# A change to a kernel

A Trainium2 kernel in raw Bass. Each change is traced through the code before it is run; then its result is given, and at the end why.

## The inputs

From the reference program:

~~~python
kernel_name = 'mk_perceiver_d2_seqx_r4_3bd6bf'
~~~

The reference program's inputs, by name, type and shape:

~~~text
x: float32 [1, 128, 256]
ctx_1024: float32 [1, 12544, 256]
mask_BxS2_bk0: bool [1, 12544]
L0_xattn_Wq: float32 [256, 1024]
L0_xattn_Wkv: float32 [256, 2048]
L0_xattn_Wo: float32 [1024, 256]
L0_xattn_bo: float32 [256]
L0_attn_alpha: float32 []
L0_attn_Wq: float32 [256, 256]
L0_attn_bq: float32 [256]
L0_attn_Wk: float32 [256, 256]
L0_attn_bk: float32 [256]
L0_attn_Wv: float32 [256, 256]
L0_attn_bv: float32 [256]
L0_attn_W_o: float32 [16, 16, 16]
L0_attn_Wfc: float32 [256, 256]
L0_attn_bfc: float32 [256]
L0_ffn_Wg: float32 [256, 8]
L0_ffn_bg: float32 [8]
L0_ffn_W1: float32 [8, 256, 512]
L0_ffn_b1: float32 [8, 512]
L0_ffn_W2: float32 [8, 512, 256]
L0_ffn_b2: float32 [8, 256]
L1_xattn_W: float32 [256, 256]
L1_xattn_b: float32 [256]
L1_attn_W_xproj: float32 [256, 96]
L1_attn_W_dt: float32 [64, 256]
L1_attn_b_dt: float32 [256]
L1_attn_A_log: float32 [256, 16]
L1_attn_D: float32 [256]
L1_ffn_gate_w: float32 [32, 256]
L1_ffn_gate_bias: float32 [32]
L1_ffn_expert_gate: float32 [32, 128, 256]
L1_ffn_expert_up: float32 [32, 128, 256]
L1_ffn_expert_down: float32 [32, 256, 128]
L1_ffn_shared_gate: float32 [256, 256]
L1_ffn_shared_up: float32 [256, 256]
L1_ffn_shared_down: float32 [256, 256]
~~~

## The kernel

This version passes the check below. Parts that the changes do not touch are left out, as marked.

~~~python
from contextlib import ExitStack
import concourse.bass as bass
from concourse import mybir
F32 = mybir.dt.float32
F32R = mybir.dt.float32r
BF16 = mybir.dt.bfloat16
I32 = mybir.dt.int32
U8 = mybir.dt.uint8
ALU = mybir.AluOpType
ACT = mybir.ActivationFunctionType
AX_X = mybir.AxisListType.X
P = 128
D = 256
KT = D // P
EPS = 1e-5
BIG = 1e30
NT = 7
CK = NT * P
HK = CK // 2
H0, DH0 = 16, 64
H1, DH1 = 16, 16
HPT = P // DH1
# ... lines 23 to 25 left out
EA = E1 + NS1
GR, TG, TE = 4, 2, 8
NST, DTR = 16, 64
def build(nc, t, out, stop=9):
    with ExitStack() as top:
        def sb(name, shape, dt=F32, ctx=top):
            return ctx.enter_context(nc.sbuf_tensor(name, shape, dt))
        ps = top.enter_context(nc.psum_tensor("ps", [P, 8, 512], F32))
        named = {}
        def sem(name):
            if name not in named:
                named[name] = top.enter_context(nc.semaphore(name))
            return named[name]
        count = {}
        def link(eng, ins, name):
            count[name] = count.get(name, 0) + 1
            ins.then_inc(sem(name), 1)
            eng.wait_ge(sem(name), count[name])
        v = {}
        def keep(name, shape, dt=F32):
            v[name] = sb(name, shape, dt)
            return v[name]
# ... lines 48 to 94 left out
        def norm_scalar(act, n):
            act.wait_ge(sem("var_ready"), n + 1)
            nc.scalar.activation(sd[:, :], vare[:, :], ACT.Sqrt).then_inc(sem("sd_ready"), 1)
        def norm_tensor(pe, n):
            pe.wait_ge(sem("xn_ready"), n + 1)
            for k in range(KT):
                mm = nc.tensor.transpose(ps[:, 7, k * P:(k + 1) * P], xn[:, k * P:(k + 1) * P], ident[:, :])
            mm.then_inc(sem("xn_turned"), 1)
            pe.wait_ge(sem("xnT_ready"), n + 1)
# ... lines 104 to 121 left out
            v["wd"] = sb("wd", [P, EA, D], F32, experts)
# ... lines 123 to 127 left out
def finish(nc, sem, res, out, stages):
    with nc.Block() as block:
        @block.sync
        def _(sp):
            if stages < 6:
                for n, c in (("mix1_in", 32), ("w1_in", 16), ("w2_in", 16), ("b1_in", 16), ("router0_in", 48), ("late_in", 16 * 6), ("wx_in", 32), ("wd_in", 16 * (stages > 4))):
                    if c:
                        sp.wait_ge(sem(n), c)
            sp.wait_ge(sem("res_ready"), stages)
            sp.dma_start(out[:, :], res[:, :]).then_inc(sem("out_stored"), 16)
            sp.wait_ge(sem("out_stored"), 16)
def by_pair(x):
    return x[:, :, :].rearrange("p (m s) q -> p m s q", s=2)
def q_ps(ps):
    return ps[:, 0:2, :].rearrange("p b (m q) -> p (b m) q", q=P)
def stage_context(nc, t, sb, sem, link, ps, norms, v):
# ... lines 144 to 149 left out
    PIECES = H0
    FIRST = 6
    SCALE = DH0 ** -0.5
    W = H0 * DH0
    with ExitStack() as keep:
        U = sb("U", [P, H0, D], F32, keep)
        den = sb("den", [P, H0], F32, keep)
        with ExitStack() as loop:
# ... lines 158 to 160 left out
            qh = sb("qh", [P, H0, P], F32R, loop)
            ql = sb("ql", [P, H0, P], F32R, loop)
            K = sb("K", [P, H0, CK], F32R, loop)
# ... lines 164 to 183 left out
            UT = raw[:, 0:2 * D].rearrange("p (s k q) -> p s k q", s=2, k=KT)
            oT = raw[:, 2 * D:2 * D + H0 // 2 * P].rearrange("p (m q) -> p m q", q=P)
            S = [ps[:, 2 * i:2 * i + 2, 0:HK] for i in range(2)]
            pT_ps = ps[:, 4:6, :].rearrange("p b n -> p (b n)")[:, 0:CK]
            O = ps[:, 6, 0:D]
            halves = (slice(0, DH0), slice(DH0, P))
            def piece_bank(g, first):
                return 4 + g % 4 if first else 7
            def piece_of(g, s):
                return 2 * (g // 2) + s, slice((g % 2) * HK, (g % 2 + 1) * HK)
            with nc.Block() as block:
# ... lines 195 to 212 left out
                    def nought(x):
                        return v["zero"][:, 0:1].unsqueeze(2).broadcast_to([P, x.shape[1], x.shape[2]])
                    def split(raw, hi, lo, ready, n):
                        nc.gpsimd.tensor_tensor(hi[:, :, :], raw[:, :, :], nought(raw), ALU.add).then_inc(sem("split_hi"), 1)
                        pool.wait_ge(sem("split_hi"), n)
                        nc.gpsimd.tensor_tensor(lo[:, :, :], raw[:, :, :], hi[:, :, :].bitcast(F32),
                                                ALU.subtract).then_inc(sem(ready), 1)
# ... lines 220 to 261 left out
                def _(act):
# ... lines 263 to 275 left out
                    def high_parts(g, first=False):
                        for s in range(2):
                            h, cols = piece_of(g, s)
                            nc.scalar.copy(K[halves[s], h, cols], ps[halves[s], piece_bank(g, first), 0:HK]).then_inc(
                                sem("kh_ready"), 1)
                    def exp_step(u):
                        par, h, b = (u // H0) % 2, u % H0, u % 2
                        nc.scalar.activation(al[:, b:b + 1], nm[:, 1 - par, h:h + 1], ACT.Exp,
                                             bias=nm[:, par, h:h + 1], scale=-1.0)
                        nc.scalar.activation(prob[:, :, :], S[b], ACT.Exp, bias=nm[:, par, h:h + 1],
                                             scale=1.0, accum_out=rs[:, b:b + 1]).then_inc(sem("exp_done"), 1)
# ... lines 287 to 313 left out
                    def turned_sums(m):
                        act.wait_ge(sem("U_turned"), m + 1)
                        nc.scalar.copy(raw[:, 0:2 * D], ps[:, 7, :]).then_inc(sem("UT_ready"), 1)
# ... lines 317 to 321 left out
                def _(dve):
# ... lines 323 to 333 left out
                    ins.then_inc(sem("ql_ready"), 1)
                    def low_parts(g, first=False):
                        for s in range(2):
                            h, cols = piece_of(g, s)
                            ins = nc.vector.tensor_tensor(K[halves[1 - s], h, cols], ps[halves[s], piece_bank(g, first), 0:HK],
                                                          K[halves[s], h, cols].bitcast(F32), ALU.subtract)
                        ins.then_inc(sem("kl_ready"), 1)
                    def max_step(u):
                        nc.vector.tensor_reduce(nmx[:, :], S[u % 2], mybir.AxisListType.XY, ALU.max,
                                                negate=True).then_inc(sem("chunk_max"), 1)
                    def new_max(u):
                        par, h = (u // H0) % 2, u % H0
                        nc.vector.tensor_tensor(nm[:, par, h:h + 1], nm[:, 1 - par, h:h + 1], nmx[:, :],
                                                ALU.min).then_inc(sem("max_done"), 1)
# ... lines 348 to 382 left out
                    def scale_sums(m):
                        h = 2 * m
                        dve.wait_ge(sem("pv_free"), 2 + H0 * (chunks - 1) + h + 2)
                        link(dve, nc.vector.reciprocal(rden[:, h:h + 2], den[:, h:h + 2]), "post_chain")
                        nc.vector.tensor_scalar(U[:, h, :], U[:, h, :], rden[:, h:h + 1], None, ALU.mult)
                        nc.vector.tensor_scalar(U[:, h + 1, :], U[:, h + 1, :], rden[:, h + 1:h + 2], None,
                                                ALU.mult).then_inc(sem("U_scaled"), 1)
                    def outputs(m):
                        dve.wait_ge(sem("projected"), m + 1)
                        nc.vector.tensor_copy(oT[halves[0], m, :], ps[halves[0], 7, 0:P])
                        nc.vector.tensor_copy(oT[halves[1], m, :], ps[halves[0], 7, P:2 * P]).then_inc(sem("oT_ready"), 1)
                    with dve.Fori(0, last) as i:
                        round_of(i, False)
# ... lines 396 to 401 left out
                def _(pe):
# ... lines 403 to 410 left out
                    def piece(g, b, first=False):
                        m, n = g // 2, 0
                        for w, c in ((wkh, cTh[b]), (wkl, cTh[b]), (wkh, cTl[b])):
                            if first and g == 0 and n == KT:
                                pe.wait_ge(sem("wk_split"), 2)
                            if first and g == 0 and n == 2 * KT:
                                pe.wait_ge(sem("cT_ready"), 1)
                            for k in range(KT):
                                mm = nc.tensor.matmul(ps[:, piece_bank(g, first), 0:HK], w[:, k, m * P:(m + 1) * P],
                                                      c[:, k, (g % 2) * HK:(g % 2 + 1) * HK],
                                                      start=(n == 0), stop=(n == 3 * KT - 1))
                                n += 1
                        mm.then_inc(sem("piece_done"), 1)
                    def scores(u):
                        h, b = u % H0, u % 2
                        for half in range(2):
                            cols = slice(half * HK, (half + 1) * HK)
                            nc.tensor.matmul(S[b][:, half, :], qh[:, h, :], K[:, h, cols], start=True, stop=False)
                            mm = nc.tensor.matmul(S[b][:, half, :], ql[:, h, :], K[:, h, cols], start=False, stop=True)
                        mm.then_inc(sem("scores_done"), 1)
                    pe.wait_ge(sem("split_hi"), 1)
                    pe.wait_ge(sem("wkh_ready"), 1)
                    for g in range(PIECES):
                        if g >= 4:
                            pe.wait_ge(sem("kl_ready"), g - 3)
                        piece(g, 0, True)
                        if g == FIRST:
                            pe.wait_ge(sem("ql_doubled"), 1)
# ... lines 439 to 441 left out
                    def round_of(i, end):
                        for u in range(steps):
# ... lines 444 to 451 left out
                            if makes:
# ... lines 453 to 455 left out
                                piece(g, (c + 1) % 2)
                            if not (end and u + 2 >= steps):
                                if u % 2 == 0:
                                    pe.wait_ge(sem("kl_ready"), i * steps + ((u + 2) // H0 * PIECES + (u + 2) % H0 + 2))
                                scores(u + 2)
                            if not makes and g % 2 == 1 and g > 1:
                                project(g // 2 - 1)
                            if g == 0:
# ... lines 464 to 474 left out
                            mm.then_inc(sem("pv_done"), 1)
                            if not makes and g % 2 == 0 and g > 0:
                                turn(g // 2 - 1)
                    def turn(m):
                        if m == 0:
                            pe.wait_ge(sem("kl_ready"), PIECES * chunks)
                        else:
                            pe.wait_ge(sem("oT_ready"), m)
                        pe.wait_ge(sem("U_scaled"), m + 1)
                        for s in range(2):
                            for k in range(KT):
                                col = s * D + k * P
                                mm = nc.tensor.transpose(ps[:, 7, col:col + P], U[:, 2 * m + s, k * P:(k + 1) * P],
                                                         ident[:, :])
                        mm.then_inc(sem("U_turned"), 1)
                    def project(m):
                        if m == 0:
                            pe.wait_ge(sem("post_in"), 48)
                        pe.wait_ge(sem("UT_ready"), m + 1)
                        for s in range(2):
                            for k in range(KT):
                                mm = nc.tensor.matmul(ps[0:DH0, 7, s * P:(s + 1) * P],
                                                      wv[:, k, (2 * m + s) * DH0:(2 * m + s + 1) * DH0], UT[:, s, k, :],
                                                      start=(k == 0), stop=(k == KT - 1))
                        mm.then_inc(sem("projected"), 1)
                    with pe.Fori(0, last) as i:
                        round_of(i, False)
                    round_of(last, True)
                    pe.wait_ge(sem("consts_ready"), 1)
                    pe.wait_ge(sem("oT_ready"), H0 // 2 - 1)
                    nc.tensor.matmul(ps[:, 0, 0:D], ones[0:1, :], v["brow"][0:1, 0:D], start=True, stop=False)
                    for m in range(H0 // 2):
                        if m == H0 // 2 - 1:
# ... lines 508 to 513 left out
def stage_mix1(nc, t, sb, sem, link, ps, norms, v):
    norm_vector, norm_scalar, norm_tensor = norms
    res, xnT, ident = v["res"], v["xnT"], v["ident"]
    wg, wu, wd, below = v["wg"], v["wu"], v["wd"], v["below"]
    FACTOR = 2.5
    EB = 4
    blocks = [range(e, min(e + EB, EA)) for e in range(0, EA, EB)]
    with ExitStack() as own:
        sc = sb("f_sc", [P, E1], F32, own)
        ch = sb("f_ch", [P, E1], F32, own)
        best = sb("f_best", [P, GR, 8], F32, own)
        gs = sb("f_gs", [P, GR], F32, own)
        gsel = sb("f_gsel", [P, GR], F32, own)
        grank = sb("f_grank", [P, GR], F32, own)
        gw = sb("f_gw", [P, GR, GR], F32, own)
        gt = sb("f_gt", [P, GR, GR], F32, own)
        top = sb("f_top", [P, TE], F32, own)
        over = sb("f_over", [P, E1], F32, own)
        same = sb("f_same", [P, E1], F32, own)
        PAD = E1 // 2
        run = [sb(f"f_run{i}", [P, PAD + E1], F32, own) for i in range(2)]
        sel = sb("f_sel", [P, E1], F32, own)
        one = sb("f_one", [P, 2], F32, own)
        comb = sb("f_comb", [P, EA], F32, own)
        gate = [sb(f"f_gate{i}", [P, EB * F1], F32, own) for i in range(2)]
        act_ = [sb(f"f_act{i}", [P, EB, P], F32, own) for i in range(2)]
        acc = [res[:, :], sb("f_acc", [P, D], F32, own)[:, :]]
        def y_of(n, j):
            return ps[:, 4 + 2 * (n % 2) + j // 2, (j % 2) * D:(j % 2 + 1) * D]
        with nc.Block() as block:
            @block.vector
            def _(dve):
                for i in range(2):
                    nc.vector.memset(run[i][:, 0:PAD], 0.0)
                norm_vector(dve, 5)
                def gated(n):
                    b, w = n % 2, len(blocks[n]) * P
                    dve.wait_ge(sem("gate_ready"), n + 1)
                    if n >= 2:
                        dve.wait_ge(sem("y5_part"), n - 1)
                    nc.vector.tensor_tensor(act_[b][:, :, :].rearrange("p e q -> p (e q)")[:, 0:w], gate[b][:, 0:w],
                                            ps[:, 2 + b, 0:w], ALU.mult).then_inc(sem("act_ready"), 1)
                dve.wait_ge(sem("logits1_exp"), 1)
                link(dve, nc.vector.tensor_scalar(sc[:, :], sc[:, :], 1.0, None, ALU.add), "mix1_chain")
                link(dve, nc.vector.reciprocal(sc[:, :], sc[:, :]), "mix1_chain")
                link(dve, nc.vector.tensor_tensor(ch[:, :], sc[:, :], v["br1"][:, :], ALU.add), "mix1_chain")
                for k in range(GR):
                    ins = nc.vector.max(best[:, k, :], ch[:, k * 8:(k + 1) * 8])
                link(dve, ins, "mix1_chain")
                link(dve, nc.vector.tensor_tensor(gs[:, :], best[:, :, 0], best[:, :, 1], ALU.add), "mix1_chain")
                rank_select(nc, dve, link, "mix1_chain", gs[:, :], GR, TG, gw[:, :, :], gt[:, :, :], grank[:, :],
                            gsel[:, :], below)
                link(dve, nc.vector.tensor_tensor(ch[:, :].rearrange("p (g e) -> p g e", g=GR),
                                                  ch[:, :].rearrange("p (g e) -> p g e", g=GR),
                                                  gsel[:, :].unsqueeze(2).broadcast_to([P, GR, E1 // GR]), ALU.mult), "mix1_chain")
                gated(0)
                link(dve, nc.vector.max(top[:, :], ch[:, :]), "mix1_chain")
                link(dve, nc.vector.tensor_scalar(run[0][:, PAD:], ch[:, :], top[:, TE - 1:TE], None, ALU.is_equal), "mix1_chain")
                link(dve, nc.vector.tensor_scalar(over[:, :], ch[:, :], top[:, TE - 1:TE], None, ALU.is_gt), "mix1_chain")
                nc.vector.tensor_reduce(one[:, 0:1], over[:, :], AX_X, ALU.add)
                nc.vector.tensor_copy(same[:, :], run[0][:, PAD:])
                a, shift = 0, 1
                while shift < E1:
                    link(dve, nc.vector.tensor_tensor(run[1 - a][:, PAD:], run[a][:, PAD:],
                                                      run[a][:, PAD - shift:PAD + E1 - shift], ALU.add), "mix1_chain")
                    a, shift = 1 - a, 2 * shift
                link(dve, nc.vector.tensor_scalar(sel[:, :], run[a][:, PAD:], one[:, 0:1], float(TE), ALU.add,
                                                  ALU.is_le), "mix1_chain")
                link(dve, nc.vector.tensor_tensor(sel[:, :], sel[:, :], same[:, :], ALU.mult), "mix1_chain")
                link(dve, nc.vector.tensor_tensor(sel[:, :], sel[:, :], over[:, :], ALU.add), "mix1_chain")
                gated(1)
                link(dve, nc.vector.tensor_tensor(sel[:, :], sel[:, :], sc[:, :], ALU.mult), "mix1_chain")
                link(dve, nc.vector.tensor_reduce(one[:, 0:1], sel[:, :], AX_X, ALU.add), "mix1_chain")
                link(dve, nc.vector.tensor_scalar(one[:, 0:1], one[:, 0:1], 1e-20, None, ALU.add), "mix1_chain")
                link(dve, nc.vector.reciprocal(one[:, 1:2], one[:, 0:1]), "mix1_chain")
                nc.vector.memset(comb[:, E1:EA], 1.0)
                nc.vector.tensor_scalar(comb[:, 0:E1], sel[:, :], one[:, 1:2], FACTOR, ALU.mult,
                                        ALU.mult).then_inc(sem("mix1_chain_done"), 1)
                dve.wait_ge(sem("mix1_chain_done"), 1)
                def add(n):
                    dve.wait_ge(sem("y5_part"), n + 1)
                    for j, e in enumerate(blocks[n]):
                        y, w = y_of(n, j), comb[:, e:e + 1]
                        if e == 1:
                            ins = nc.vector.tensor_scalar(acc[1], y, w, None, ALU.mult)
                        else:
                            if e > 1:
                                dve.wait_ge(sem("y5_added"), e - 1)
                            ins = nc.vector.scalar_tensor_tensor(acc[e % 2], y, w, acc[e % 2], ALU.mult, ALU.add)
                        ins.then_inc(sem("y5_added"), 1)
                for n in range(len(blocks)):
                    if n + 2 < len(blocks):
                        gated(n + 2)
                    add(n)
                dve.wait_ge(sem("y5_added"), EA)
                nc.vector.tensor_tensor(res[:, :], res[:, :], acc[1], ALU.add).then_inc(sem("res_ready"), 1)
            @block.scalar
            def _(act):
                norm_scalar(act, 5)
                act.wait_ge(sem("logits1_done"), 1)
                nc.scalar.activation(sc[:, :], ps[:, 6, 0:E1], ACT.Exp, scale=-1.0).then_inc(sem("logits1_exp"), 1)
                def silu(n):
                    b, w = n % 2, len(blocks[n]) * F1
                    act.wait_ge(sem("gu_done"), n + 1)
                    if n >= 2:
                        act.wait_ge(sem("act_ready"), n - 1)
                    nc.scalar.activation(gate[b][:, 0:w], ps[:, b, 0:w], ACT.Silu).then_inc(sem("gate_ready"), 1)
                for n in range(len(blocks)):
                    silu(n)
            @block.tensor
            def _(pe):
                norm_tensor(pe, 5)
                for k in range(KT):
                    mm = nc.tensor.matmul(ps[:, 6, 0:E1], xnT[:, k, :], v["wr1"][:, k, :], start=(k == 0), stop=(k == KT - 1))
                mm.then_inc(sem("logits1_done"), 1)
                pe.wait_ge(sem("mix1_in"), 32)
                pe.wait_ge(sem("wd_in"), 16)
                def gate_up(n):
                    if n >= 2:
                        pe.wait_ge(sem("act_ready"), n - 1)
                    for bank, m in ((n % 2, wg), (2 + n % 2, wu)):
                        for j, e in enumerate(blocks[n]):
                            for k in range(KT):
                                mm = nc.tensor.matmul(ps[:, bank, j * P:(j + 1) * P], m[:, k, e * F1:(e + 1) * F1],
                                                      xnT[:, k, :], start=(k == 0), stop=(k == KT - 1))
                    mm.then_inc(sem("gu_done"), 1)
                def down(n):
                    pe.wait_ge(sem("act_ready"), n + 1)
                    if n >= 2:
                        pe.wait_ge(sem("y5_added"), EB * (n - 1))
                    for j, e in enumerate(blocks[n]):
                        mm = nc.tensor.matmul(y_of(n, j), act_[n % 2][:, j, :], wd[:, e, :], start=True, stop=True)
                    mm.then_inc(sem("y5_part"), 1)
                gate_up(0)
                pe.wait_ge(sem("logits1_exp"), 1)
                for n in range(len(blocks)):
                    if n + 1 < len(blocks):
                        gate_up(n + 1)
                    down(n)
def stage_scan(nc, t, sb, sem, link, ps, norms, v):
    norm_vector, norm_scalar, norm_tensor = norms
    res, xn, xnT, ones, tri = v["res"], v["xn"], v["xnT"], v["ones"], v["tri"]
    LOG_EPS, CLAMP = -7.0, 20.0
    BD = 64
    NB = D // BD
    W = BD * NST
    with ExitStack() as own:
        ea = sb("e_ea", [P, D * NST], F32, own)
        dtT = sb("e_dtT", [DTR, P], F32, own)
        bc = sb("e_bc", [P, 2 * NST], F32, own)
        z = sb("e_z", [P, D], F32, own)
        pos = sb("e_pos", [P, D], F32, own)
        u = sb("e_u", [P, D], F32, own)
        s1 = sb("e_s", [P, D], F32, own)
        s2 = sb("e_s2", [P, D], F32, own)
        poly = sb("e_poly", [P, D], F32, own)
        delta = sb("e_delta", [P, D], F32, own)
        dx = sb("e_dx", [P, D], F32, own)
        y = sb("e_y", [P, D], F32, own)
        la = [sb(f"e_la{i}", [P, W], F32, own) for i in range(NB)]
        R = [sb(f"e_R{i}", [P, W], F32, own) for i in range(2)]
        inv = [sb(f"e_inv{i}", [P, W], F32, own) for i in range(2)]
        g = [sb(f"e_g{i}", [P, W], F32, own) for i in range(2)]
        def cn(x):
            return x.rearrange("p (c n) -> p c n", n=NST)
        def over_states(x):
            return x.unsqueeze(2).broadcast_to([P, BD, NST])
        def over_channels(x):
            return x.unsqueeze(1).broadcast_to([P, BD, NST])
        def bank2(n):
            return ps[:, n:n + 2, :].rearrange("p b n -> p (b n)")
        with nc.Block() as block:
            @block.sync
            def _(sp):
                sp.dma_start(ea[:, :], t["alog"].partition_broadcast(P)).then_inc(sem("alog_in"), 16)
                sp.dma_start(v["wu"][:, :, :], t["wu1"]).then_inc(sem("mix1_in"), 16)
                sp.dma_start(v["wd"][:, :, :], t["wd1"]).then_inc(sem("wd_in"), 16)
            @block.gpsimd
            def _(pool):
                def inputs(n):
                    b, cols = n % 2, slice(n * BD, (n + 1) * BD)
                    if n >= 2:
                        pool.wait_ge(sem("sum_done"), n - 1)
                    nc.gpsimd.tensor_tensor(cn(g[b][:, :]), over_states(dx[:, cols]), over_channels(bc[:, 0:NST]),
                                            ALU.mult).then_inc(sem("g_ready"), 1)
                pool.wait_ge(sem("dx_ready"), 1)
# ... lines 700 to 752 left out
                def decay(n):
                    if n < 2:
                        link(dve, nc.vector.tensor_tensor(cn(la[n][:, :]), over_states(delta[:, n * BD:(n + 1) * BD]),
                                                          cn(ea[:, n * W:(n + 1) * W]), ALU.mult), "scan_chain")
                    else:
                        dve.wait_ge(sem("la_product"), n - 1)
                    nc.vector.tensor_scalar(la[n][:, :], la[n][:, :], -1.0, LOG_EPS, ALU.mult, ALU.max).then_inc(sem("la_ready"), 1)
                def inputs(n):
                    b = n % 2
                    dve.wait_ge(sem("logR_done"), n + 1)
                    if n >= 2:
                        dve.wait_ge(sem("gi_ready"), n - 1)
                    nc.vector.tensor_scalar(inv[b][:, :], bank2(2 * b), -1.0, CLAMP, ALU.mult, ALU.min).then_inc(sem("neg_ready"), 1)
                def weighted(n):
                    b = n % 2
                    dve.wait_ge(sem("g_ready"), n + 1)
                    dve.wait_ge(sem("inv_ready"), n + 1)
                    nc.vector.tensor_tensor(g[b][:, :], g[b][:, :], inv[b][:, :], ALU.mult).then_inc(sem("gi_ready"), 1)
                def outputs(n):
                    b = n % 2
                    dve.wait_ge(sem("sum_done"), n + 1)
                    dve.wait_ge(sem("CR_ready"), n + 1)
                    link(dve, nc.vector.tensor_tensor(la[n][:, :], bank2(4 + 2 * b), R[b][:, :], ALU.mult), "scan_chain")
                    nc.vector.tensor_reduce(y[:, n * BD:(n + 1) * BD], cn(la[n][:, :]), AX_X, ALU.add).then_inc(sem("y4_ready"), 1)
                    dve.wait_ge(sem("y4_ready"), n + 1)
# ... lines 778 to 790 left out
            def _(pe):
# ... lines 792 to 798 left out
                mm.then_inc(sem("dt_done"), 1)
                nc.tensor.matmul(ps[:, 6, 0:D], ones[0:1, :], v["bdt"][:, :], start=True, stop=False)
                pe.wait_ge(sem("dtT_ready"), 1)
                nc.tensor.matmul(ps[:, 6, 0:D], dtT[:, :], v["wdt"][:, :], start=False, stop=True).then_inc(sem("z_done"), 1)
                pe.wait_ge(sem("bc_ready"), 1)
                pe.wait_ge(sem("absz_ready"), 1)
                def log_R(n):
                    pe.wait_ge(sem("la_ready"), n + 1)
                    if n >= 2:
                        pe.wait_ge(sem("R_ready"), n - 1)
                        pe.wait_ge(sem("neg_ready"), n - 1)
                    for k in range(2):
                        mm = nc.tensor.matmul(ps[:, 2 * (n % 2) + k, :], tri[:, :], la[n][:, k * 512:(k + 1) * 512],
                                              start=True, stop=True)
                    mm.then_inc(sem("logR_done"), 1)
                def sums(n):
                    pe.wait_ge(sem("gi_ready"), n + 1)
                    if n >= 2:
                        pe.wait_ge(sem("y4_ready"), n - 1)
                    for k in range(2):
                        mm = nc.tensor.matmul(ps[:, 4 + 2 * (n % 2) + k, :], tri[:, :], g[n % 2][:, k * 512:(k + 1) * 512],
                                              start=True, stop=True)
                    mm.then_inc(sem("sum_done"), 1)
# ... lines 822 to 827 left out
def stage_relu_context(nc, t, sb, sem, link, ps, norms, v):
# ... lines 829 to 832 left out
    with ExitStack() as own:
# ... lines 834 to 839 left out
        qh = sb("d_qh", [P, KT, P], F32R, own)
        ql = sb("d_ql", [P, KT, P], F32R, own)
        kT = sb("d_kT", [P, KT, CK], F32, own)
        kTh = sb("d_kTh", [P, KT, CK], F32R, own)
        kTl = sb("d_kTl", [P, KT, CK], F32R, own)
# ... lines 845 to 849 left out
        U = sb("d_U", [P, D], F32, own)
# ... lines 851 to 856 left out
        S = ps[:, 2:4, 0:HK]
        O = ps[:, 6, 0:D]
        KG = 2 * KT
        NG = (NT + 1) // 2
        KB = [7, 4, 5, 7]
        PG = [range(0, 4), range(4, NT)]
        def part(x, g):
            return x[:, g // 2, (g % 2) * HK:(g % 2 + 1) * HK]
        def tiles_of(n):
            return slice(2 * n, min(2 * n + 2, NT))
        with nc.Block() as block:
            @block.sync
            def _(sp):
                sp.dma_start(raw[1][:, :, :], t["ctxT"][1]).then_inc(sem("dctx_in1"), 16)
                for b in range(2):
                    sp.dma_start(mrow[b][:, :], t["mask"][b:b + 1, :]).then_inc(sem(f"dmask_in{b}"), 16)
                with sp.Fori(1, chunks // 2) as i:
                    for b in range(2):
                        sp.wait_ge(sem("ds_done"), i * 2 + (b - 1))
                        sp.dma_start(raw[b][:, :, :], t["ctxT"][bass.ds(i * 2 + b, 1)].rearrange(
                            "o p k n -> p (o k) n")).then_inc(sem(f"dctx_in{b}"), 16)
                        sp.dma_start(mrow[b][:, :], t["mask"][bass.ds(i * 2 + b, 1), :]).then_inc(sem(f"dmask_in{b}"), 16)
            @block.gpsimd
            def _(pool):
                def split_low(b):
                    nc.gpsimd.tensor_tensor(cTl[:, :, :], raw[b][:, :, :], cTh[:, :, :].bitcast(F32),
                                            ALU.subtract).then_inc(sem("dcTl_ready"), 1)
                def keys_low(g):
                    nc.gpsimd.tensor_tensor(part(kTl, g), part(kT, g), part(kTh, g).bitcast(F32),
                                            ALU.subtract).then_inc(sem("dkTl_ready"), 1)
                for g in range(KG):
                    pool.wait_ge(sem("dkTh_ready"), g + 1)
# ... lines 889 to 891 left out
                def round_of(i, end):
                    for b in range(2):
                        if end and b == 1:
                            break
                        for g in range(KG):
                            pool.wait_ge(sem("dkTh_ready"), i * (2 * KG) + (KG * (b + 1) + g + 1))
                            keys_low(g)
                        if not end:
                            pool.wait_ge(sem("dcTh_ready"), i * 2 + (b + 3))
                            split_low(b)
                with pool.Fori(0, last) as i:
                    round_of(i, False)
                round_of(last, True)
            @block.scalar
            def _(act):
                def keys(g):
                    nc.scalar.activation(part(kT, g), ps[:, g % 2, 0:HK], ACT.Relu, bias=bx[:, g // 2:g // 2 + 1],
                                         scale=1.0).then_inc(sem("dkT_ready"), 1)
                def split_high(b):
                    nc.scalar.copy(cTh[:, :, :], raw[b][:, :, :]).then_inc(sem("dcTh_ready"), 1)
# ... lines 912 to 920 left out
                def rows_high(b, n):
                    dst = kNh[b][:, tiles_of(n), :].rearrange("p a d -> p (a d)")
                    nc.scalar.copy(dst, ps[:, KB[n], 0:dst.shape[1]]).then_inc(sem("dkNh_ready"), 1)
                def exp_step(b):
                    nc.scalar.activation(al[:, b:b + 1], nm[:, 1 - b:2 - b], ACT.Exp, bias=nm[:, b:b + 1], scale=-1.0)
                    nc.scalar.activation(prob[:, :, :], S, ACT.Exp, bias=nm[:, b:b + 1], scale=1.0,
                                         accum_out=rs[:, b:b + 1]).then_inc(sem("dexp_done"), 1)
# ... lines 928 to 937 left out
                def round_of(i, end):
                    for b in range(2):
                        more = not (end and b == 1)
                        if more:
                            act.wait_ge(sem("dk_turned"), i * (2 * NG) + NG * (b + 1))
# ... lines 943 to 945 left out
                        if not end:
                            act.wait_ge(sem(f"dctx_in{b}"), i * 16 + 32)
                            split_high(b)
                        for n, tiles in enumerate(PG):
                            act.wait_ge(sem("dp_turned"), i * 4 + (2 * b + n + 1))
                            cols = slice(tiles[0] * P, (tiles[-1] + 1) * P)
                            nc.scalar.copy(pTh[:, cols], ps[:, 4 + n, 0:len(tiles) * P]).then_inc(sem("dpTh_ready"), 1)
                        if more:
                            for n in range(NG):
# ... lines 955 to 959 left out
                with act.Fori(0, last) as i:
                    round_of(i, False)
                round_of(last, True)
            @block.vector
            def _(dve):
# ... lines 965 to 969 left out
                dve.wait_ge(sem("dq_ready"), KT)
                link(dve, nc.vector.tensor_copy(qh[:, :, :], qT[:, :, :]), "relu_chain")
                nc.vector.tensor_tensor(ql[:, :, :], qT[:, :, :], qh[:, :, :].bitcast(F32),
                                        ALU.subtract).then_inc(sem("dq_split"), 1)
                def mask(b):
                    nc.vector.tensor_scalar(mneg[b][:, :], mrow[b][:, :], -BIG, None, ALU.mult).then_inc(sem("dmask_ready"), 1)
                def keys_high(g):
                    nc.vector.tensor_copy(part(kTh, g), part(kT, g)).then_inc(sem("dkTh_ready"), 1)
                def rows_low(b, n):
                    hi = kNh[b][:, tiles_of(n), :].rearrange("p a d -> p (a d)").bitcast(F32)
                    nc.vector.tensor_tensor(kNl[b][:, tiles_of(n), :].rearrange("p a d -> p (a d)"),
                                            ps[:, KB[n], 0:hi.shape[1]], hi, ALU.subtract).then_inc(sem("dkNl_ready"), 1)
                def chunk_max():
                    nc.vector.tensor_reduce(nmx[:, :], S, mybir.AxisListType.XY, ALU.max, negate=True).then_inc(sem("dchunk_max"), 1)
                def new_max(b):
                    nc.vector.tensor_tensor(nm[:, b:b + 1], nm[:, 1 - b:2 - b], nmx[:, :], ALU.min).then_inc(sem("dmax_done"), 1)
# ... lines 986 to 997 left out
                def round_of(i, end):
                    for b in range(2):
                        more = not (end and b == 1)
                        if more:
                            dve.wait_ge(sem("ds_done"), i * 2 + (b + 1))
                            dve.wait_ge(sem(f"dmask_in{1 - b}"), i * 16 + 16 * (b + 1))
                            mask(1 - b)
                            for g in range(KG):
                                dve.wait_ge(sem("dkT_ready"), i * (2 * KG) + (KG * (b + 1) + g + 1))
                                keys_high(g)
                        for n, tiles in enumerate(PG):
                            dve.wait_ge(sem("dpTh_ready"), i * 4 + (2 * b + n + 1))
                            cols = slice(tiles[0] * P, (tiles[-1] + 1) * P)
                            nc.vector.tensor_tensor(pTl[:, cols], ps[:, 4 + n, 0:len(tiles) * P],
                                                    pTh[:, cols].bitcast(F32), ALU.subtract).then_inc(sem("dpTl_ready"), 1)
                        if more:
                            dve.wait_ge(sem("dkNh_ready"), i * (2 * NG) + (NG * (b + 1) + 1))
# ... lines 1015 to 1024 left out
                        nc.vector.scalar_tensor_tensor(den[:, :], den[:, :], al[:, b:b + 1], rs[:, b:b + 1],
                                                       ALU.mult, ALU.add)
                        dve.wait_ge(sem("dpv_done"), i * 2 + (b + 1))
                        nc.vector.scalar_tensor_tensor(U[:, :], U[:, :], al[:, b:b + 1], O,
                                                       ALU.mult, ALU.add).then_inc(sem("du_free"), 1)
                with dve.Fori(0, last) as i:
                    round_of(i, False)
                round_of(last, True)
                dve.wait_ge(sem("du_free"), chunks + 2)
                link(dve, nc.vector.reciprocal(rden[:, :], den[:, :]), "relu_chain")
                nc.vector.scalar_tensor_tensor(res[:, :], U[:, :], rden[:, 0:1], res[:, :], ALU.mult,
                                               ALU.add).then_inc(sem("res_ready"), 1)
            @block.tensor
            def _(pe):
                def keys(g):
                    m, n = g // 2, 0
                    for w, c in ((wxh, cTh), (wxl, cTh), (wxh, cTl)):
                        for k in range(KT):
                            mm = nc.tensor.matmul(ps[:, g % 2, 0:HK], w[:, k, m * P:(m + 1) * P],
                                                  c[:, k, (g % 2) * HK:(g % 2 + 1) * HK],
                                                  start=(n == 0), stop=(n == 3 * KT - 1))
                            n += 1
                    mm.then_inc(sem("dk_done"), 1)
                def turn_keys(n):
                    for a, tile in enumerate(range(NT)[tiles_of(n)]):
                        for m in range(KT):
                            mm = nc.tensor.transpose(ps[:, KB[n], a * D + m * P:a * D + (m + 1) * P],
                                                     kT[:, m, tile * P:(tile + 1) * P], ident[:, :])
                    mm.then_inc(sem("dk_turned"), 1)
                def scores(b, low_parts):
                    for half in range(2):
                        cols = slice(half * HK, (half + 1) * HK)
                        nc.tensor.matmul(S[:, half, :], one_b[:, :], mneg[b][:, cols], start=True, stop=False)
                        for n, (q, c) in enumerate(((qh, kTh), (ql, kTh), (qh, kTl))):
                            if n == 2 and half == 0:
                                pe.wait_ge(sem("dkTl_ready"), low_parts)
                            for k in range(KT):
                                mm = nc.tensor.matmul(S[:, half, :], q[:, k, :], c[:, k, cols], start=False,
                                                      stop=(n == 2 and k == KT - 1))
                    mm.then_inc(sem("ds_done"), 1)
                pe.wait_ge(sem("wx_split"), 1)
                pe.wait_ge(sem("dcTl_ready"), 1)
                for g in range(KG):
                    if g == 2:
                        norm_tensor(pe, 3)
                        pe.wait_ge(sem("wx_in"), 32)
                        for m in range(KT):
                            for k in range(KT):
                                mm = nc.tensor.matmul(ps[:, 6, m * P:(m + 1) * P], wx[:, k, m * P:(m + 1) * P],
                                                      xnT[:, k, :], start=(k == 0), stop=(k == KT - 1))
                        mm.then_inc(sem("dq_done"), 1)
                    if g >= 2:
                        pe.wait_ge(sem("dkT_ready"), g - 1)
                    keys(g)
                pe.wait_ge(sem("dkT_ready"), KG)
                for n in range(NG):
                    if n == 3:
                        pe.wait_ge(sem("dkNl_ready"), 1)
                    turn_keys(n)
                pe.wait_ge(sem("dq_split"), 1)
                pe.wait_ge(sem("d_ones"), 1)
                pe.wait_ge(sem("dmask_ready"), 1)
                pe.wait_ge(sem("dkTh_ready"), KG)
                scores(0, KG)
                def round_of(i, end):
                    for b in range(2):
                        more = not (end and b == 1)
                        if more:
                            pe.wait_ge(sem("dcTl_ready"), i * 2 + (b + 2))
# ... lines 1094 to 1097 left out
                        pe.wait_ge(sem("dexp_done"), i * 2 + (b + 1))
                        for n, tiles in enumerate(PG):
                            pe.wait_ge(sem("dkNl_ready"), i * (2 * NG) + (NG * b + 2 + n))
                            for k in tiles:
# ... lines 1102 to 1128 left out
                with pe.Fori(0, last) as i:
                    round_of(i, False)
                round_of(last, True)
def rank_select(nc, dve, link, name, val, n, k, wins, ties, rank, sel, below):
    by_i = val.unsqueeze(2).broadcast_to([P, n, n])
    by_j = val.unsqueeze(1).broadcast_to([P, n, n])
    nc.vector.tensor_tensor(wins, by_j, by_i, ALU.is_gt)
    link(dve, nc.vector.tensor_tensor(ties, by_j, by_i, ALU.is_equal), name)
    link(dve, nc.vector.tensor_tensor(ties, ties, below[:, 0:n, 0:n], ALU.mult), name)
    link(dve, nc.vector.tensor_tensor(wins, wins, ties, ALU.add), name)
    link(dve, nc.vector.tensor_reduce(rank, wins, AX_X, ALU.add), name)
    link(dve, nc.vector.tensor_scalar(sel, rank, float(k), None, ALU.is_lt), name)
def stage_mix0(nc, t, sb, sem, link, ps, norms, v):
# ... lines 1142 to 1144 left out
    FT = F0 // P
    with ExitStack() as own:
# ... lines 1147 to 1157 left out
        with nc.Block() as block:
            @block.gpsimd
            def _(pool):
                pool.wait_ge(sem("wx_in"), 32)
                nc.gpsimd.tensor_copy(v["d_wxh"][:, :, :], v["wx"][:, :, :]).then_inc(sem("wxh_ready"), 1)
                pool.wait_ge(sem("wxh_ready"), 1)
                nc.gpsimd.tensor_tensor(v["d_wxl"][:, :, :], v["wx"][:, :, :], v["d_wxh"][:, :, :].bitcast(F32),
                                        ALU.subtract).then_inc(sem("wx_split"), 1)
                pool.wait_ge(sem("dctx_in0"), 16)
                nc.gpsimd.tensor_copy(v["d_cTh"][:, :, :], v["d_raw0"][:, :, :]).then_inc(sem("dcTh_ready"), 1)
                pool.wait_ge(sem("dcTh_ready"), 1)
                nc.gpsimd.tensor_tensor(v["d_cTl"][:, :, :], v["d_raw0"][:, :, :], v["d_cTh"][:, :, :].bitcast(F32),
                                        ALU.subtract).then_inc(sem("dcTl_ready"), 1)
            @block.vector
            def _(dve):
# ... lines 1173 to 1175 left out
                link(dve, nc.vector.tensor_tensor(lg[:, :], ps[:, 6, 0:E0], v["bg"][:, :], ALU.add), "mix0_chain")
                nc.vector.tensor_reduce(one[:, 0:1], lg[:, :], AX_X, ALU.max, negate=True).then_inc(sem("lmax0_ready"), 1)
                dve.wait_ge(sem("lexp0_ready"), 1)
                link(dve, nc.vector.reciprocal(one[:, 2:3], one[:, 1:2]), "mix0_chain")
# ... lines 1180 to 1187 left out
                def add(e):
                    dve.wait_ge(sem("y2_part"), e + 1)
                    y, w = ps[:, 4 + e % 2, 0:D], comb[:, e:e + 1]
                    if e == 1:
                        ins = nc.vector.tensor_scalar(acc[1], y, w, None, ALU.mult)
                    else:
                        if e > 1:
                            dve.wait_ge(sem("y2_added"), e - 1)
                        ins = nc.vector.scalar_tensor_tensor(acc[e % 2], y, w, acc[e % 2], ALU.mult, ALU.add)
                    ins.then_inc(sem("y2_added"), 1)
# ... lines 1198 to 1212 left out
                def rectified(e):
                    act.wait_ge(sem("h0_done"), e + 1)
                    if e >= 2:
                        act.wait_ge(sem("y2_part"), e - 1)
                    for f in range(FT):
                        ins = nc.scalar.activation(hT[e % 2][:, f, :], ps[:, e % 4, f * P:(f + 1) * P], ACT.Relu,
                                                   bias=b1[:, e * FT + f:e * FT + f + 1], scale=1.0)
                    ins.then_inc(sem("hT0_ready"), 1)
# ... lines 1221 to 1228 left out
            def _(pe):
# ... lines 1230 to 1234 left out
                def hidden(e):
                    if e >= 4:
                        pe.wait_ge(sem("hT0_ready"), e - 3)
                    for f in range(FT):
                        for k in range(KT):
                            mm = nc.tensor.matmul(ps[:, e % 4, f * P:(f + 1) * P], w1[:, k, e, f * P:(f + 1) * P],
                                                  xnT[:, k, :], start=(k == 0), stop=(k == KT - 1))
                    mm.then_inc(sem("h0_done"), 1)
                def down(e):
                    pe.wait_ge(sem("hT0_ready"), e + 1)
                    if e >= 2:
                        pe.wait_ge(sem("y2_added"), e - 1)
                    for f in range(FT):
                        mm = nc.tensor.matmul(ps[:, 4 + e % 2, 0:D], hT[e % 2][:, f, :], w2[:, e * FT + f, :],
                                              start=(f == 0), stop=(f == FT - 1))
                    mm.then_inc(sem("y2_part"), 1)
# ... lines 1251 to 1254 left out
                for e in range(E0):
# ... lines 1256 to 1260 left out
                    if e == 5:
                        pe.wait_ge(sem("combT_ready"), 1)
                        nc.tensor.matmul(ps[:, 7, 0:D], combT[:, :], v["b2"][:, :], start=True, stop=True).then_inc(sem("y2_done"), 1)
def stage_band(nc, t, sb, sem, link, ps, norms, v):
    norm_vector, norm_scalar, norm_tensor = norms
    res, xnT, ident, ones, row0, hmask, dist = (v[n] for n in ("res", "xnT", "ident", "ones", "row0", "hmask", "dist"))
    SCALE = DH1 ** -0.5
    MAX_W, MIN_W = 120.0, 24.0
    with ExitStack() as own:
# ... lines 1270 to 1286 left out
        def part(x, m):
            return x[:, m * HPT:(m + 1) * HPT, :]
        def heads(x, m):
            return x[:, m * HPT:(m + 1) * HPT]
        def by_head(x):
            return x.rearrange("p (h d) -> p h d", h=H1)
        with nc.Block() as block:
# ... lines 1294 to 1312 left out
            def _(pool):
                pool.wait_ge(sem("s1_max"), 1)
                nc.gpsimd.tensor_tensor(part(s, 0), part(s, 0), heads(mx, 0).unsqueeze(2).broadcast_to([P, HPT, P]),
                                        ALU.subtract).then_inc(sem("s1_shifted0"), 1)
# ... lines 1317 to 1382 left out
            def _(act):
                norm_scalar(act, 1)
                act.wait_ge(sem("band_in"), 112)
                nc.scalar.activation(sg[:, 0:1], v["alpha"][:, :], ACT.Exp, scale=-1.0).then_inc(sem("ea_ready"), 1)
                act.wait_ge(sem("signal_ready"), 1)
                nc.scalar.activation(sg[:, 7:8], sg[:, 6:7], ACT.Exp, scale=-1.0).then_inc(sem("es_ready"), 1)
                for m, shifted in enumerate(("s1_shifted0", "s1_shifted")):
                    act.wait_ge(sem(shifted), 1)
                    nc.scalar.activation(part(s, m), part(s, m), ACT.Exp).then_inc(sem(f"p1_ready{m}"), 1)
                act.wait_ge(sem("p1_turned"), 1)
                nc.scalar.copy(sT[:, 0:8, :], ps[:, 2:4, :].rearrange("p b (h q) -> p (b h) q", h=4)).then_inc(sem("p1T_a"), 1)
            @block.tensor
            def _(pe):
# ... lines 1396 to 1398 left out
                for k in range(KT):
                    nc.tensor.matmul(ps[:, 6, 0:1], ones[:, :], flu[:, k:k + 1], start=(k == 0), stop=(k == KT - 1))
                nc.tensor.matmul(ps[:, 6, 1:2], row0[:, :], flu[:, 0:1], start=True, stop=True).then_inc(sem("fluct_sum"), 1)
                for w, col in ((v["aq"], 0), (v["ak"], D)):
                    for m in range(KT):
# ... lines 1404 to 1446 left out
def layout(inputs):
    import numpy as np
    a = {k: np.asarray(x) for k, x in inputs.items()}
    def rows(w):
        return w.reshape(w.shape[0] // P, P, -1).transpose(1, 0, 2)
    def cols(b):
        return b.reshape(-1, P).T
    def side_by_side(routed, shared):
        return rows(np.concatenate([a[routed].reshape(E1 * F1, D), a[shared]], 0).T)
# ... lines 1456 to 1484 left out
def kernel(**inputs):
# ... lines 1486 to 1492 left out
    for name, a in arrays.items():
        t[name] = nc.dram_tensor(f"in_{name}", a.shape, _mybir.dt.from_np(a.dtype), kind="ExternalInput").ap()
    out = nc.dram_tensor("out", (P, D), F32, kind="ExternalOutput").ap()
# ... lines 1496 to 1499 left out
~~~

## The check

Each version is built for the chip and then run in the instruction-level simulator with its race detector on. The run must end, and the outputs must be finite and agree with the reference within bounds. A version can fail by a data race, a semaphore race, a deadlock, NaN or inf, wrong values, a read of memory that it has not written, or a refusal by the build. The simulator fills memory that was never written with NaN and refuses most reads of bytes that still belong to an earlier tile. The race detector takes semaphore waits and drains, with what follows from them, as order. Queue order serves between TensorE's matmuls and transposes, except in the row-tile case below; on another engine it does not order a compute instruction's write after an earlier compute instruction's read, whatever the distance. It also counts as data races, when nothing orders them, two engines on one PSUM bank and 32-partition quadrant, reads included; two matmuls from different row tiles of one tiling mode into one bank and quadrant; and two Pool instructions in which different Q7 cores both read or both write the same 16 partitions, the cores being counted from each operand's start partition. A wait on an engine's compute instruction covers its earlier compute instructions. Most reads of SBUF or PSUM bytes last written under another tensor's name are refused, padding included.

## Change 1, to the kernel above

~~~diff
--- before.py
+++ after.py
@@ -550,7 +550,7 @@
                     b, w = n % 2, len(blocks[n]) * P
                     dve.wait_ge(sem("gate_ready"), n + 1)
                     if n >= 2:
-                        dve.wait_ge(sem("y5_part"), n - 1)
+                        dve.wait_ge(sem("y5_part"), EB * (n - 1))
                     nc.vector.tensor_tensor(act_[b][:, :, :].rearrange("p e q -> p (e q)")[:, 0:w], gate[b][:, 0:w],
                                             ps[:, 2 + b, 0:w], ALU.mult).then_inc(sem("act_ready"), 1)
                 dve.wait_ge(sem("logits1_exp"), 1)
@@ -591,8 +591,8 @@
                                         ALU.mult).then_inc(sem("mix1_chain_done"), 1)
                 dve.wait_ge(sem("mix1_chain_done"), 1)
                 def add(n):
-                    dve.wait_ge(sem("y5_part"), n + 1)
                     for j, e in enumerate(blocks[n]):
+                        dve.wait_ge(sem("y5_part"), e + 1)
                         y, w = y_of(n, j), comb[:, e:e + 1]
                         if e == 1:
                             ins = nc.vector.tensor_scalar(acc[1], y, w, None, ALU.mult)
@@ -602,9 +602,9 @@
                             ins = nc.vector.scalar_tensor_tensor(acc[e % 2], y, w, acc[e % 2], ALU.mult, ALU.add)
                         ins.then_inc(sem("y5_added"), 1)
                 for n in range(len(blocks)):
+                    add(n)
                     if n + 2 < len(blocks):
                         gated(n + 2)
-                    add(n)
                 dve.wait_ge(sem("y5_added"), EA)
                 nc.vector.tensor_tensor(res[:, :], res[:, :], acc[1], ALU.add).then_inc(sem("res_ready"), 1)
             @block.scalar
@@ -642,8 +642,8 @@
                     if n >= 2:
                         pe.wait_ge(sem("y5_added"), EB * (n - 1))
                     for j, e in enumerate(blocks[n]):
-                        mm = nc.tensor.matmul(y_of(n, j), act_[n % 2][:, j, :], wd[:, e, :], start=True, stop=True)
-                    mm.then_inc(sem("y5_part"), 1)
+                        nc.tensor.matmul(y_of(n, j), act_[n % 2][:, j, :], wd[:, e, :], start=True,
+                                         stop=True).then_inc(sem("y5_part"), 1)
                 gate_up(0)
                 pe.wait_ge(sem("logits1_exp"), 1)
                 for n in range(len(blocks)):
~~~

### Trace

1. The hunks in order.
- `gated`: the wait on `y5_part` before writing `act_[b]` goes from `n - 1` to `EB * (n - 1)`.
- `add`: the wait `y5_part >= n + 1`, once per block, becomes `y5_part >= e + 1`, once per expert. It guards reads of `y_of(n, j)` in PSUM banks 4 to 7.
- Vector's main loop: `add(n)` now comes before `gated(n + 2)`.
- `down`: each matmul increments `y5_part`, where only the block's last one did.

2. Constants. `EB = 4`. The best-of-group loop takes `ch[:, k * 8:(k + 1) * 8]` for GR = 4 groups, so E1 is 32. `EA = E1 + NS1`; the line giving NS1 is left out. Blocks 0 to 7 therefore hold four experts each, and any shared experts follow in block 8 or later.

3. Does the new count in `gated` match the increments? `act_[n % 2]` was last read by `down(n - 2)`. After blocks 0 to n-2 the count is 4(n-1), because all of those blocks are full for n up to 8.
- n = 2 waits for 4, which is `down(0)` complete.
- n = 5 waits for 16, which is `down(3)` complete.
- n = 8 waits for 28, which is `down(6)` complete.

The write-after-read on `act_` stays covered by `dve.wait_ge(sem("y5_part"), EB * (n - 1))`.

4. Can the swapped loop order stall?
- Tensor issues gate_up(0), gate_up(1), down(0), gate_up(2), down(1), gate_up(3), down(2).
- down(0) and down(1) need `act_ready` 1 and 2, which come from `gated(0)` and `gated(1)`, both ahead of Vector's loop. add(0) needs counts 1 to 4 from down(0), so it proceeds.
- gated(2) needs `gate_ready` 3, so silu(2) and gate_up(2); the latter needs only `act_ready` 1. add(1) needs 5 to 8 from down(1), which is queued after gate_up(2).
- down(2) needs `act_ready` 3 and `y5_added` 4, and Vector supplies both before add(2).
- At the middle, gated(5) follows add(3), and down(5) needs `y5_added` 16, which is add(3) complete.
- At the end, add runs without gated, and the last `down` has its `act_ready` from two trips earlier.

No cycle forms.

5. Is `y5_part` still met by one set of increments? Every increment comes from TensorE in program order, and the Trainium skill's TensorE page states that matmuls start and complete in that order. So `e + 1` means that matmuls 0 to e are complete. The data of slot e is present when Vector reads it.

6. Is that enough for the bank, though? `y_of(n, j)` is `ps[:, 4 + 2 * (n % 2) + j // 2, (j % 2) * D:(j % 2 + 1) * D]`. For n = 0, j = 0 and j = 1 are bank 4, columns 0-255 and 256-511; j = 2 and j = 3 share bank 5. Both span all 128 partitions, so the same four quadrants.
- Vector at e = 0 passes on `y5_part >= 1` and runs `scalar_tensor_tensor(acc[0], y, ...)`, reading bank 4.
- Tensor has no wait inside the `for j, e` loop of `down(0)`. Its matmul for j = 1 writes bank 4 straight after the one for j = 0.

7. Does another line order that pair? Vector's earlier waits are on `gate_ready`, `logits1_exp`, `mix1_chain` and `mix1_chain_done`; none of them follows the j = 1 matmul. Tensor's only wait on `y5_added` in `down` is for n >= 2, at the head of the block, and names earlier blocks. The old `dve.wait_ge(sem("y5_part"), n + 1)` counted only the last matmul of a block; it was the edge, and it is gone. The pair is unordered.

8. Disjoint columns do not help. The Trainium skill's PSUM page says that a TensorE write and a VectorE read in one bank and quadrant collide whichever columns they touch, and tells authors to guard by bank and quadrant. The check counts this as a data race.

9. Repetition. e = 2 reads bank 5 against the j = 3 write. e = 4 reads bank 6 after a wait for 5, against the j = 1 write of `down(1)`; gated(2) has only seen count 4. The odd slots of a bank are safe, since both its matmuls are counted by then.

10. Remaining places. `acc[e % 2]` keeps its `y5_added >= e - 1` wait. Reuse of banks two blocks later is held by `y5_added >= EB * (n - 1)`. Both are sound.

11. Weighing: counts, liveness and values hold, but the finer wait lets Vector read one half of a PSUM bank while Tensor may be writing the other half. The missing order does not depend on the schedule, so the forecast is a data race by bank conflict, first at e = 0 in bank 4.

Verdict before the run: it fails with a data race (chance of passing: 4 in 100).

### Result

The version failed with a data race.

~~~text
PsumBankConflict: PSUM bank conflict (core 0): DVE READ(ps) and the earlier PE WRITE(ps) both use PSUM bank 4, partitions 0-31, and nothing orders them: the earlier instruction is PE instruction #9952 and engine DVE is only synchronized with PE instructions through #9951.
Prior Instruction I-6976 :  PE Matmult out=[dt.float32@ps_set+2304:[[4096, 128], [1, 256]]] in=[dt.float32@wd_set+256:[[8704, 128], [1, 256]], dt.float32@f_act0_set+128:[[512, 128], [1, 128]]] start_tensor_calc=True stop_tensor_calc=True tile_size=(128, 128) tile_position=(0, 0)  update:S[y5_part]++1
Current Instruction I-6778 : DVE TensorScalarPtr wait:S[y5_part]>=1 out=[dt.float32@res_set:[[256, 128], [1, 256]]] in=[dt.float32@ps_set+2048:[[4096, 128], [1, 256]], dt.float32@f_comb_set:[[34, 128], [1, 1]], dt.float32@res_set:[[256, 128], [1, 256]]] op0=AluOpType.mult reverse0=False op1=AluOpType.add reverse1=False apply_transpose=False is_tensor_scalar_addr=False is_scalar_tensor_tensor=True is_tensor_tensor_scan=False negate_second_output=False  update:S[y5_added]++1
~~~

## Trying a fix

Steps 6 and 7 found this fault: PE instruction #9952 writes `ps_set+2304` (bank 4, column 256; weight `wd_set+256`, so e = 1), while Vector, synchronized only through #9951 by `y5_part>=1`, reads `ps_set+2048` in that bank. This repair counts both matmuls of each bank.

~~~diff
--- before.py
+++ after.py
@@ -593,5 +593,5 @@
                 def add(n):
                     for j, e in enumerate(blocks[n]):
-                        dve.wait_ge(sem("y5_part"), e + 1)
+                        dve.wait_ge(sem("y5_part"), min(e + 2 - j % 2, EA))
                         y, w = y_of(n, j), comb[:, e:e + 1]
                         if e == 1:
~~~

Even slots now wait for e + 2 and odd slots for e + 1, so every matmul of the bank precedes its first read. The cap `EA` covers a lone last expert; the message's `f_comb_set` row of 34 makes the last block a pair anyway. Both counted matmuls lie in the same `down`, without a wait between them, so no new stall arises. Bank reuse stays behind `y5_added`. The remaining risk is a second fault behind the first. Chance of passing: 95 in 100.

The patched version passed the check.

The run confirms that the patched counts end and give right values with no race in the simulator; the patched version was not run on a chip. The patch cures the fault. It gives up Vector's read of an even slot while the second matmul of the same bank is outstanding, but keeps the overlap between the two banks of a block. The odd slot's wait is already met by the even slot's.

## Why change 1 failed

The deciding rule is the check's: two engines may not use one PSUM bank and quadrant without an order between them. The Trainium skill's PSUM page states it too, disjoint columns included. Before the change, the one increment per block came after all of its matmuls, so no bank was read half written.

A chip could be harmed (not run): the PSUM page measured such overlaps as `PSUM_COLLISION`, status 1004, mostly with wrong data for the reader.

The trace in hindsight. The forecast was right. Steps 6 to 8 decided it, naming the very pair. Recounted, `EB * (n - 1)` gives 4, 16 and 28 at n = 2, 5 and 8, and `down(5)` waits for 16 in `y5_added`, as written. Step 2 inferred E1 = 32 with NS1 left out; `f_comb_set` with row 34 gives EA = 34, so block 8 holds two experts, which fits. Step 7's list of Vector's earlier waits could not cover the left-out `norm_vector`; the message's "only synchronized with PE instructions through #9951" settles that doubt. The failing run stopped at the conflict and did not test the liveness of step 4 to the end; the patched version keeps the swapped loop order and the count in `gated`, and it ran to the end.

To carry over. When a semaphore is made finer so that a reader starts earlier, check that the reader is still ordered against every access by another engine to the same PSUM bank and quadrant. An increment per matmul may stay, as it does in the patch; a wait that counts only the first of two matmuls is too low where the second writes the same bank with no other order to the read.
